# A change to a kernel

A Trainium2 kernel in raw Bass. Each change is traced through the code before it is run; then its result is given, and at the end why.

## The inputs

From the reference program:

~~~python
kernel_name = 'mk_macaron_d2_jaxref_r8_4e11c7'
~~~

The reference program's inputs, by name, type and shape:

~~~text
L0_attn_hidden_states: float32 [1, 1024, 512]
L0_attn_w_qkv: float32 [768, 512]
L0_attn_b_qkv: float32 [768]
L0_attn_w_dense: float32 [512, 512]
L0_attn_b_dense: float32 [512]
L0_ffn_gate_w: float32 [16, 512]
L0_ffn_bias: float32 [16]
L0_ffn_Wg: float32 [16, 256, 512]
L0_ffn_Wu: float32 [16, 256, 512]
L0_ffn_Wd: float32 [16, 512, 256]
L0_ffn_Sg: float32 [256, 512]
L0_ffn_Su: float32 [256, 512]
L0_ffn_Sd: float32 [512, 256]
L1_attn_Wqkv: float32 [512, 384]
L1_attn_bqkv: float32 [384]
L1_attn_Wo: float32 [128, 512]
L1_attn_bo: float32 [512]
L1_ffn_up: float32 [16, 32, 128]
L1_ffn_down: float32 [16, 128, 32]
L1_ffn_perm: int32 [512]
~~~

## The kernel

This version passes the check below. Parts that the changes do not touch are left out, as marked.

~~~python
from contextlib import ExitStack
import concourse.bass as bass
from concourse import mybir
ALU = mybir.AluOpType
ACT = mybir.ActivationFunctionType
AX = mybir.AxisListType
F32 = mybir.dt.float32
F32R = mybir.dt.float32r
BF16 = mybir.dt.bfloat16
I32 = mybir.dt.int32
U32 = mybir.dt.uint32
P = 128
S = 1024
H = 512
T = S // P
KT = H // P
CH = 512
NCH = S // CH
EPS = 1e-5
E = 16
TOPK = 4
# ... lines 22 to 25 left out
W_COLS = GU_COLS + IT * H
RING = 8
AHEAD = 6
IN_XN = 3
OUTS = 4
NB = (S * TOPK + E * (P - 1)) // P
RAW = 5
# ... lines 33 to 35 left out
ROW = H + E
HEADS, KV, HD = 32, 8, 16
QPK = HEADS // KV
# ... lines 39 to 58 left out
    def load_x(self, eng, rows, second=False):
# ... lines 60 to 131 left out
    def __init__(self, sem, name="norm", turned_only=False):
# ... lines 133 to 148 left out
        last = m.nc.tensor.transpose(bank[:, k * P:(k + 1) * P], m.xn[:, t, k * P:(k + 1) * P], m.ident[:, :])
# ... lines 150 to 167 left out
def moe_layer(m, name):
# ... lines 169 to 171 left out
    with ExitStack() as ctx:
        def sb(what, shape, dt=F32):
            return ctx.enter_context(nc.sbuf_tensor(f"{name}_{what}", shape, dt))
        def sem(what):
            return m.semaphore(f"{name}_{what}")
# ... lines 177 to 196 left out
        def load_raw(eng, slot, e):
            at = slot * W_COLS
            eng.dma_start(raw[:, at:at + GU_COLS], m.dram["w_gu"][e]).then_inc(raw_in[slot], 16)
            eng.dma_start(raw[:, at + GU_COLS:at + W_COLS], m.dram["w_down"][e]).then_inc(raw_in[slot], 16)
        with ExitStack() as part:
            def sb(what, shape, dt=F32):
                return part.enter_context(nc.sbuf_tensor(f"{name}_{what}", shape, dt))
            def pb(what, shape, dt=F32):
                return part.enter_context(nc.psum_tensor(f"{name}_{what}", shape, dt))
# ... lines 206 to 208 left out
            zeros = sb("zeros", [P, H])
# ... lines 210 to 227 left out
            before = sb("before", [P, P], BF16)
# ... lines 229 to 240 left out
            at, n_place, n_block = T * E * E, T * TOPK * P, T * TOPK * NB
# ... lines 242 to 398 left out
            def _(act):
# ... lines 400 to 404 left out
                def zt_hi_of(b, s):
# ... lines 406 to 408 left out
                    nc.scalar.copy(zt_hi[s][:, :], turn[s][:, 0:FI]).then_inc(zt_hi_done, 1)
                act.wait_ge(gate_in, 16)
                nc.scalar.copy(gate_hi[:, :, :], gate_raw[:, :, :]).then_inc(gate_hi_done, 1)
                parts = {T - 3: SHARED_PARTS[0:2], T - 2: SHARED_PARTS[2:4], T - 1: SHARED_PARTS[4:]}
                for t in range(T):
# ... lines 414 to 416 left out
                    for cols in parts.get(t, []):
                        nc.scalar.copy(w_hi[:, cols], shared[:, cols]).then_inc(w_hi_done, 1)
# ... lines 419 to 421 left out
                for t in range(T + 2):
                    if t < T:
                        silu_of(t, t % 2)
                    if t == 0:
                        act.wait_ge(score_turned, 1)
                        nc.scalar.copy(score[:, :, :], logits[0][:, 0:T * E].rearrange("p (t e) -> p t e", t=T)).then_inc(score_done, 1)
# ... lines 428 to 430 left out
            def _(dve):
# ... lines 432 to 440 left out
                def add(t, s):
                    dve.wait_ge(y_done, t + 1)
                    nc.vector.scalar_tensor_tensor(out=m.x[:, t, :], in0=y[s][:, :], scalar=0.5, in1=m.x[:, t, :],
                                                   op0=ALU.mult, op1=ALU.add).then_inc(x_done, 1)
# ... lines 445 to 457 left out
                def choose():
                    dve.wait_ge(compared, 2 * E - 1)
                    nc.vector.tensor_reduce(rank[:, :, :], beats[:, :, :, :], AX.X, ALU.add).then_inc(route, 1)
# ... lines 461 to 468 left out
                    nc.vector.tensor_reduce(total[:, :], chosen[:, :, :], AX.X, ALU.add).then_inc(route, 1)
                    dve.wait_ge(route, 4)
                    nc.vector.tensor_scalar(total[:, :], total[:, :], 1e-20, None, ALU.add).then_inc(route, 1)
# ... lines 472 to 477 left out
                def place_tokens():
# ... lines 479 to 482 left out
                    nc.vector.tensor_reduce(blocks[:, :], over[:, :, :], AX.X, ALU.add).then_inc(route, 1)
                    dve.wait_ge(route, 8)
                    nc.vector.scalar_tensor_tensor(out=ahead[:, :, :], in0=blocks[:, :].unsqueeze(1).broadcast_to([P, E, E]), scalar=1.0,
                                                   in1=tie[:, :].rearrange("p (a b) -> p a b", a=E),
                                                   op0=ALU.add, op1=ALU.mult).then_inc(route, 1)
                    dve.wait_ge(route, 9)
                    nc.vector.tensor_reduce(first[:, :], ahead[:, :, :], AX.X, ALU.add).then_inc(route, 1)
                    dve.wait_ge(route, 10)
                    nc.vector.scalar_tensor_tensor(out=place[:, :, :], in0=first[:, :].unsqueeze(1).broadcast_to([P, T, E]), scalar=float(P),
                                                   in1=counts[:, 0:T * E].rearrange("p (t e) -> p t e", t=T),
                                                   op0=ALU.mult, op1=ALU.add).then_inc(route, 1)
# ... lines 494 to 497 left out
                    nc.vector.tensor_reduce(slot[:, :, :], pick[:, :, :, :], AX.X, ALU.add).then_inc(route, 1)
# ... lines 499 to 506 left out
                    nc.vector.scalar_tensor_tensor(out=within[:, :, :], in0=block_f[:, :, :], scalar=-float(P), in1=slot[:, :, :],
                                                   op0=ALU.mult, op1=ALU.add).then_inc(within_done, 1)
# ... lines 509 to 523 left out
                def map_tokens():
# ... lines 525 to 527 left out
                    nc.vector.scalar_tensor_tensor(out=token_of[:, :], in0=logits[0][:, 0:NB], scalar=float(S), in1=padding[:, :],
                                                   op0=ALU.add, op1=ALU.add).then_inc(token_done, 1)
                def tables():
# ... lines 531 to 534 left out
                    nc.vector.tensor_reduce(expert_f[:, :], begun[:, :, :], AX.X, ALU.add).then_inc(route, 1)
# ... lines 536 to 540 left out
                    nc.vector.tensor_reduce(raw_f[:, :], begun_at[:, :, :], AX.X, ALU.add).then_inc(route, 1)
# ... lines 542 to 553 left out
                for c in range(NCH):
                    cols = slice(c * CH, (c + 1) * CH)
                    dve.wait_ge(sig_done, c + 1)
                    nc.vector.tensor_scalar(score_t[:, cols], score_t[:, cols], gate_bias[:, 0:1], None, ALU.add).then_inc(score_b, 1)
# ... lines 558 to 572 left out
def routed_blocks(m, name, sem, xn_rows, acc_rows, raw, raw_in, load_raw, down_w,
                  silu, z, zt_hi, zt_lo, token_of, expert_of, raw_at, first_of, gathered, rows_out):
    nc = m.nc
    with ExitStack() as ctx:
        def sb(what, shape, dt=F32):
            return ctx.enter_context(nc.sbuf_tensor(f"{name}_{what}", shape, dt))
        def pb(what, shape, dt=F32):
            return ctx.enter_context(nc.psum_tensor(f"{name}_{what}", shape, dt))
        out_rows = [m.xn[:, s, :] for s in range(OUTS)]
        xn_half = m.xn[:, OUTS:T, :].rearrange("p t h -> p (t h)")
        rows = [xn_half[:, s * ROW:(s + 1) * ROW] for s in range(IN_XN)] + m.in_spare
# ... lines 584 to 630 left out
        def _(sp):
# ... lines 632 to 652 left out
            if m.w_qkv is not None:
                sp.dma_start(m.w_qkv[:, :, :], m.dram["w_qkv"]).then_inc(m.early_in, 16)
            if m.tables is not None:
                sp.dma_start(perm_row_i[:, :], m.dram["perm"].rearrange("(a h) -> a h", a=1).broadcast_to([P, H])).then_inc(m.early_in, 16)
                sp.dma_start(perm_col_i[:, :], m.dram["perm_col"]).then_inc(m.early_in, 16)
                sp.dma_start(index_row[:, :], m.dram["index_row"].rearrange("(a h) -> a h", a=1).broadcast_to([P, H])).then_inc(m.early_in, 16)
                sp.dma_start(index_col[:, :], m.dram["index_col"]).then_inc(m.early_in, 16)
                sp.dma_start(m.tables.up[:, :, :], m.dram["up"]).then_inc(m.early_in, 16)
                sp.dma_start(m.tables.down[:, :, :], m.dram["down"]).then_inc(m.early_in, 16)
# ... lines 662 to 664 left out
        def _(pool):
            for b in range(-AHEAD, NB + 3):
# ... lines 667 to 672 left out
                if there(b - 3):
# ... lines 674 to 679 left out
                    pool.indirect_dma_start(acc_rows[a], bass.IndirectOffsetOnAxis(ap=token_of[:, b - 3:b - 2].bitcast(U32), axis=0),
                                            out_rows[(b - 3) % OUTS], None, compute_op=ALU.add).then_inc(scattered[a], 16)
        @block.tensor
        def _(pe):
            def step(b, c):
                s = c % 2
                if there(b):
                    at = pe.value_load(raw_at[0:1, bass.ds(b, 1)], min_val=0, max_val=(RAW - 1) * W_COLS)
# ... lines 688 to 727 left out
        def _(act):
            def step(b, c):
                s = c % 2
                if there(b + 1):
                    expert = act.value_load(expert_of[0:1, bass.ds(b + 1, 1)], min_val=1, max_val=E)
                    at = act.value_load(raw_at[0:1, bass.ds(b + 1, 1)], min_val=0, max_val=(RAW - 1) * W_COLS)
# ... lines 734 to 744 left out
                if there(b - 3):
# ... lines 746 to 749 left out
                    nc.scalar.copy(out_rows[(c - 3) % OUTS], y[1 - s][:, :]).then_inc(y_out, 1)
# ... lines 751 to 755 left out
                if there(b + 2):
# ... lines 757 to 759 left out
                    ks, tokens = halves(s)
                    nc.scalar.copy(m.xt_hi[:, ks, tokens], tx[s][:, PLAIN * P:KT * P].rearrange("p (k c) -> p k c", k=SPLIT)).then_inc(tx_hi, 1)
                if there(b - 1):
# ... lines 763 to 765 left out
                    nc.scalar.copy(zt_hi[1 - s][:, :], tz[1 - s][:, 0:FI]).then_inc(tz_hi, 1)
            run(act, step)
            if m.w_qkv is not None:
                act.wait_ge(m.early_in, 16)
                act.wait_ge(y_done, NB)
                for k in range(KT):
                    nc.scalar.copy(m.qkv_hi[:, k, :], m.w_qkv[:, k, :]).then_inc(m.early_half, 1)
# ... lines 773 to 776 left out
        def _(dve):
            def step(b, c):
# ... lines 779 to 781 left out
                if there(b + 1):
                    at = dve.value_load(raw_at[0:1, bass.ds(b + 1, 1)], min_val=0, max_val=(RAW - 1) * W_COLS)
# ... lines 784 to 795 left out
                if there(b + 2):
                    ks, tokens = halves(s)
                    dve.wait_ge(tx_hi, b + 3)
                    nc.vector.tensor_copy(xt_plain[s][:, :, :], tx[s][:, 0:PLAIN * P].rearrange("p (k c) -> p k c", k=PLAIN)).then_inc(tx_plain, 1)
                    nc.vector.tensor_tensor(m.xt_lo[:, ks, tokens], tx[s][:, PLAIN * P:KT * P].rearrange("p (k c) -> p k c", k=SPLIT),
                                            m.xt_hi[:, ks, tokens].bitcast(F32), ALU.subtract).then_inc(tx_lo, 1)
# ... lines 802 to 824 left out
def butterfly_layer(m, name, out):
    nc = m.nc
    HEADS, DH, M = 16, 32, 128
    QH = P // DH
    TC = CH // P
    with ExitStack() as ctx:
        def sb(what, shape, dt=F32):
            return ctx.enter_context(nc.sbuf_tensor(f"{name}_{what}", shape, dt))
        def pb(what, shape, dt=F32):
            return ctx.enter_context(nc.psum_tensor(f"{name}_{what}", shape, dt))
        def sem(what):
            return m.semaphore(f"{name}_{what}")
# ... lines 837 to 856 left out
        def _(sp):
            if out is None:
                sp.dma_start(w_raw[:, :, :], m.dram["w1_qkv"]).then_inc(m.early_in, 16)
                sp.dma_start(wo_raw[:, :], m.dram["w1_out"]).then_inc(m.early_in, 16)
                sp.dma_start(m.full.b_qkv[:, :], m.dram["b1_qkv"]).then_inc(m.early_in, 16)
                sp.dma_start(m.full.b_out[:, :], m.dram["b1_out"].rearrange("(a h) -> a h", a=1).broadcast_to([P, H])).then_inc(m.early_in, 16)
# ... lines 863 to 879 left out
        def _(pe):
# ... lines 881 to 908 left out
            for u in range(UNITS + 1):
# ... lines 910 to 912 left out
                if u < UNITS:
                    c, j = divmod(u, KT)
                    pe.wait_ge(io_read, u + 1)
                    for r in range(QH):
                        if u >= 1 and r % 2 == 0:
                            pe.wait_ge(gelu_done, 2 * u - 1 + r // 2)
                        rows = slice(DH * r, DH * (r + 1))
# ... lines 920 to 935 left out
        def _(act):
            for t in range(T):
                hi_tile(m, act, nm, dn[t % 2], t)
                if out is None and t == TC:
                    act.wait_ge(m.early_in, FULL_IN)
                    nc.scalar.copy(m.full.w_hi[:, :, :], w_raw[:, :, :]).then_inc(m.early_half, 1)
                    nc.scalar.copy(m.full.wo_hi[:, :], wo_raw[:, :]).then_inc(m.early_half, 1)
            for u in range(UNITS + 1):
# ... lines 944 to 949 left out
                if u >= 1:
                    c, j = divmod(u - 1, KT)
                    act.wait_ge(dn_done, u)
                    nc.scalar.copy(d_hi[:, j, c * CH:(c + 1) * CH], dn[(u - 1) % 2][:, :]).then_inc(d_hi_done, 1)
        @block.vector
        def _(dve):
            def read(n):
# ... lines 957 to 960 left out
                else:
                    t = n - UNITS
                    nc.vector.scalar_tensor_tensor(out=m.x[:, t, :], in0=io[n % 2][:, :], scalar=0.5, in1=m.x[:, t, :],
                                                   op0=ALU.mult, op1=ALU.add).then_inc(io_read, 1)
# ... lines 965 to 986 left out
def full_attention_layer(m, name):
# ... lines 988 to 990 left out
    with ExitStack() as ctx:
        def sb(what, shape, dt=F32):
            return ctx.enter_context(nc.sbuf_tensor(f"{name}_{what}", shape, dt))
        def pb(what, shape, dt=F32):
            return ctx.enter_context(nc.psum_tensor(f"{name}_{what}", shape, dt))
        def sem(what):
            return m.semaphore(f"{name}_{what}")
# ... lines 998 to 1002 left out
        top = sb("top", [P, T])
# ... lines 1004 to 1009 left out
        sc = [pb(f"sc{s}", [P, S]) for s in range(2)]
# ... lines 1011 to 1021 left out
        TC = CH // P
        PROJ = 3 * NCH
        Q, K, V = range(3)
        PAIR = 2 * P
# ... lines 1026 to 1035 left out
        def _(pool):
            pool.wait_ge(m.early_in, FULL_IN)
            wait_normal(m, pool, nm, T)
            nc.gpsimd.tensor_tensor(m.x[:, :, :], m.x[:, :, :], b_out[:, :].unsqueeze(1).broadcast_to([P, T, H]),
                                    ALU.add).then_inc(x_biased, 1)
            next_rstd(m, pool)
        @block.tensor
        def _(pe):
# ... lines 1044 to 1061 left out
            def scores(t):
                if t >= 2:
                    pe.wait_ge(prob_done, t - 1)
                rows = slice(t * P, (t + 1) * P)
# ... lines 1066 to 1078 left out
            def attend(h):
                pe.wait_ge(low_keys, 2 * h + 2)
                pe.wait_ge(high_keys, 2 * h + 2)
                at = h * PAIR % CH
# ... lines 1083 to 1086 left out
            def output(t):
# ... lines 1088 to 1093 left out
                rows = slice(t * P, (t + 1) * P)
                product(nc, out_bank(t), [(o_hi[:, rows], o_lo[:, rows], wo_hi[:, :], wo_lo[:, :])]).then_inc(y_done, 1)
# ... lines 1096 to 1116 left out
        def _(act):
# ... lines 1118 to 1138 left out
            def copy_low(t):
                act.wait_ge(pt_done, NCH * t + 1)
                nc.scalar.copy(weights[:, 0:TC, t * P:(t + 1) * P],
                               pt[:, 0:CH].rearrange("p (k c) -> p k c", k=TC)).then_inc(low_keys, 1)
            def upper(c):
                act.wait_ge(attended, (c + 1) * CH // PAIR)
                nc.scalar.copy(o_hi[:, c * CH:(c + 1) * CH], pj[c][:, :]).then_inc(o_hi_done, 1)
            act.wait_ge(vt_done, 1)
            nc.scalar.copy(v[:, 0:CH], pt[:, 0:CH]).then_inc(v_done, 1)
# ... lines 1148 to 1156 left out
        def _(dve):
            def lower_half(u):
# ... lines 1159 to 1162 left out
                cols = slice(c * CH, (c + 1) * CH)
                nc.vector.scalar_tensor_tensor(out=qk_lo[a][:, cols], in0=pj[u % 2][:, :], scalar=b_qkv[:, a:a + 1],
                                               in1=qk_hi[a][:, cols].bitcast(F32), op0=ALU.add, op1=ALU.subtract).then_inc(qk_read, 1)
            for t in range(TC + 1):
                lo_tile(m, dve, nm, sc[t % 2][:, 0:CH], t)
            dve.wait_ge(m.early_in, FULL_IN)
            for u in range(PROJ):
                if TC + 1 + u < T:
                    lo_tile(m, dve, nm, sc[(TC + 1 + u) % 2][:, 0:CH], TC + 1 + u)
                lower_half(u)
            def maximum(t):
                dve.wait_ge(sc_done, t + 1)
                nc.vector.tensor_reduce(top[:, t:t + 1], sc[t % 2][:, :], AX.X, ALU.max).then_inc(top_done, 1)
                dve.wait_ge(top_done, t + 1)
                nc.vector.tensor_scalar(bias[:, t:t + 1], top[:, t:t + 1], -SCALE, None, ALU.mult).then_inc(bias_done, 1)
# ... lines 1178 to 1181 left out
            def lower(c):
                dve.wait_ge(o_hi_done, c + 1)
                cols = slice(c * CH, (c + 1) * CH)
# ... lines 1185 to 1198 left out
            for t in range(T):
                dve.wait_ge(y_done, t + 1)
                nc.vector.scalar_tensor_tensor(out=m.x[:, t, :], in0=out_bank(t), scalar=inv_total[:, t:t + 1],
                                               in1=m.x[:, t, :], op0=ALU.mult, op1=ALU.add).then_inc(x_done, 1)
# ... lines 1203 to 1208 left out
def causal_attention_layer(m, name):
    nc = m.nc
    HD, KV, QPK = 16, 8, 4
    HEADS = KV * QPK
    SCALE = 1.0 / HD
    QK_ROWS = (KV + HEADS) * HD
    Q_PART = (0, 0, 1)
    K_PART = (0, 1, 0)
    MROWS = 2
# ... lines 1218 to 1223 stand in the diff
        def sem(what):
            return m.semaphore(f"{name}_{what}")
        parts_dram = nc.dram_tensor(f"{name}_parts", [2, QK_ROWS, S], F32, kind="Internal").ap()
        v_all = m.v_all
        ks = outer.enter_context(nc.sbuf_tensor(f"{name}_keys", [P, 2 * 2 * S], BF16))[:, :]
# ... lines 1229 to 1236 stand in the diff
            at = g % 2 * S
            for a, row in enumerate(rows):
                eng.dma_start(ks.bitcast(F32)[row:row + HD, at:at + S],
                              parts_dram[K_PART[a], g * HD:(g + 1) * HD, :]).then_inc(done, 16)
        def load_queries(eng, rows, g, done):
            at = g % 2 * QG
            for a, row in enumerate(rows):
                eng.dma_start(q_f[row:row + HD, at:at + QG].rearrange("d (h s) -> d h s", h=QPK),
                              parts_dram[Q_PART[a], KV * HD + g * QPK * HD:KV * HD + (g + 1) * QPK * HD, :].rearrange(
                                  "(h d) s -> d h s", h=QPK)).then_inc(done, 16)
        dense_in, wd_half, wd_ready, x_biased = sem("dense_in"), sem("wd_half"), sem("wd_ready"), sem("x_biased")
        with ExitStack() as ctx:
            def sb(what, shape, dt=F32):
                return ctx.enter_context(nc.sbuf_tensor(f"{name}_{what}", shape, dt))
            def pb(what, shape, dt=F32):
                return ctx.enter_context(nc.psum_tensor(f"{name}_{what}", shape, dt))
# ... lines 1253 to 1264 left out
            part = [sb(f"part{s}", [P, 2, CH], F32R) for s in range(NPB)]
            vt = sb("vt", [P, S])
            xp = [pb(f"xp{s}", [P, CH]) for s in range(2)]
            pj = [pb(f"pj{s}", [P, CH]) for s in range(2)]
# ... lines 1269 to 1275 stand in the diff
            v_read, vt_done, v_done = sem("v_read"), sem("vt_done"), sem("v_done")
            part_out = [sem(f"part_out{s}") for s in range(NPB)]
            FEATS = WQ // P
            UNITS = FEATS * NCH
            TURN = [n for n in range(UNITS) if n % FEATS < FEATS - 1]
            number = {n: r for r, n in enumerate(TURN)}
            KEYS = [r for r, n in enumerate(TURN) if n % FEATS == 0]
            QUERIES = [r for r, n in enumerate(TURN) if n % FEATS == 1]
            HALF_T = T // NCH
            def v_units(n):
                return (n + 1) // FEATS
            with nc.Block() as block:
                @block.sync
                def _(sp):
# ... lines 1290 to 1296 stand in the diff
                        row = j * P
                        sp.wait_ge(part_lo_done, r + 1)
                        sp.dma_start(parts_dram[:, row:row + P, c * CH:(c + 1) * CH].rearrange("a p s -> p a s"),
                                     part[r % NPB][:, :, :].bitcast(F32)).then_inc(part_out[r % NPB], 16)
# ... lines 1301 to 1317 left out
                def _(pool):
                    rstd_gpsimd(m, pool, nm)
                    for n in range(UNITS + 3):
                        if n - 1 in number:
# ... lines 1322 to 1325 left out
                            nc.gpsimd.tensor_tensor(turned[r % 2][:, :], with_cos[r % 2][:, :], with_sin[r % 2][:, :],
                                                    ALU.add).then_inc(turned_done, 1)
# ... lines 1328 to 1333 left out
                def _(pe):
                    def unit(n):
# ... lines 1336 to 1344 left out
                        cols = slice(c * CH, (c + 1) * CH)
                        feats = slice(j * P, (j + 1) * P)
# ... lines 1347 to 1376 left out
                def _(act):
                    def read(n):
# ... lines 1379 to 1383 left out
                                act.wait_ge(rot_done, r - 1)
                            nc.scalar.activation(q_hi[r % 2][:, :], pj[n % 2][:, :], ACT.Identity,
                                                 bias=b_qkv[:, j:j + 1]).then_inc(hi_done, 1)
                        else:
# ... lines 1388 to 1395 stand in the diff
                    for n in range(UNITS + 2):
                        if n < UNITS:
                            read(n)
# ... lines 1399 to 1403 left out
                        if n - 2 in number:
# ... lines 1405 to 1408 left out
                            nc.scalar.copy(part[r % NPB][:, 0, :], turned[r % 2][:, :]).then_inc(part_hi_done, 1)
                @block.vector
                def _(dve):
# ... lines 1412 to 1423 left out
                    def straight(n):
# ... lines 1425 to 1427 left out
                        nc.vector.scalar_tensor_tensor(out=q_lo[r % 2][:, :], in0=pj[n % 2][:, :], scalar=b_qkv[:, j:j + 1],
                                                       in1=q_hi[r % 2][:, :].bitcast(F32), op0=ALU.add,
# ... lines 1430 to 1432 left out
                        nc.vector.scalar_tensor_tensor(out=with_cos[r % 2][:, :], in0=pj[n % 2][:, :], scalar=b_qkv[:, j:j + 1],
                                                       in1=cos[:, c * CH:(c + 1) * CH], op0=ALU.add, op1=ALU.mult).then_inc(cos_done, 1)
# ... lines 1435 to 1440 left out
                    nc.vector.memset(v_all[:, :, :, HD + 1:2 * HD], 0.0).then_inc(v_init, 1)
                    nc.vector.memset(v_all[:, :, :, HD:HD + 1], 1.0).then_inc(v_init, 1)
# ... lines 1443 to 1467 left out
                    for c in range(NCH):
                        nc.vector.tensor_copy(v_all[:, c * (CH // P):(c + 1) * (CH // P), :, 0:HD],
                                              xp[c][:, :].rearrange("p (t g d) -> p t g d", t=CH // P, g=KV)).then_inc(v_done, 1)
        m.qkv_hi = m.qkv_lo = None
        with ExitStack() as ctx:
            def sb(what, shape, dt=F32):
                return ctx.enter_context(nc.sbuf_tensor(f"{name}_{what}", shape, dt))
            def pb(what, shape, dt=F32):
                return ctx.enter_context(nc.psum_tensor(f"{name}_{what}", shape, dt))
            wd_hi = outer.enter_context(nc.sbuf_tensor(f"{name}_wd_hi", [P, KT, H], F32R))
            wd_lo = outer.enter_context(nc.sbuf_tensor(f"{name}_wd_lo", [P, KT, H], F32R))
            BANKS = 3
            TC = CH // P
            v_now = sb("v_now", [P, T, 2 * HD])
# ... lines 1482 to 1489 stand in the diff
            prob = [sb(f"prob{s}", [P, QPK, CH]) for s in range(2)]
            out_t = sb("out_t", [P, CH])
            inv = sb("inv", [P, TC, QPK])
            sc = [pb(f"sc{s}", [P, CH]) for s in range(BANKS)]
            mx = [pb(f"mx{s}", [P, CH]) for s in range(BANKS)]
            po = pb("po", [P, CH])
            small = pb("small", [P, CH])
            small_f = small[:, :]
            mx_done, mx_read, neg_chain, neg_done, neg_turn, neg_read = (
# ... lines 1499 to 1505 stand in the diff
            NMU = len(MAX_UNITS)
            HALF0 = sum(t < TC for t, _, _ in MAX_UNITS)
            STEPS = [(0, kb) for kb in range(TC)] + [(1, half * TC + kb) for kb in range(TC) for half in range(2)]
# ... lines 1509 to 1515 stand in the diff
                @block.sync
                def _(sp):
                    def load(rows, g, done):
                        sp.wait_ge(done, 16 * LOADS * g)
                        load_keys(sp, rows, g, done)
# ... lines 1521 to 1527 stand in the diff
                        if g == KT // 2:
                            sp.wait_ge(wd_ready, KT // 2)
                            sp.dma_start(wd_raw[:, :, :], m.dram["w_dense"][:, KT // 2:KT, :]).then_inc(dense_in, 16)
                        if g + 2 < KV:
                            sp.wait_ge(mx_done, (g + 1) * NMU)
                            load(IN_MAXIMA, g + 2, for_maxima_in)
                @block.gpsimd
                def _(pool):
# ... lines 1536 to 1543 stand in the diff
                        if some(gn * NCH + h - 1):
                            pool.wait_ge(neg_turn, gn * NCH + h - 1)
                        nc.gpsimd.tensor_copy(neg_parts[h][:, :, 0, :], neg[:, :, :]).then_inc(neg_chain, 1)
                        k += 1
# ... lines 1548 to 1550 left out
                    def put_maxima(gn, h):
                        pool.wait_ge(neg_read, gn * NCH + h + 1)
                        for a in range(MROWS):
                            pool.dma_start(q_f[MAX_AT + a:MAX_AT + a + 1, gn % 2 * QG:(gn % 2 + 1) * QG].rearrange(
                                "a (h s) -> a h s", h=QPK)[:, :, h * CH:(h + 1) * CH],
                                neg_turned[h][a * QPK:(a + 1) * QPK, :]).then_inc(neg_in[h], 16)
# ... lines 1557 to 1560 left out
                    def mask(g, u):
                        c, kb = STEPS[u]
                        o = kb * P - c * CH
                        pool.wait_ge(exp_done, g * (NS * QPK) + ((u + 1) * QPK + BANKS))
                        nc.gpsimd.affine_select(prob[u % 2][:, :, o:o + P], prob[u % 2][:, :, o:o + P], [[0, QPK], [1, P]],
                                                ALU.is_ge, 0.0, base=0, channel_multiplier=-1).then_inc(masked, 1)
                    def prepare_dense(g):
# ... lines 1568 to 1571 left out
                        if g < KT:
                            raw = wd_raw[:, g % (KT // 2), :]
                            nc.gpsimd.tensor_copy(wd_hi[:, g, :], raw).then_inc(wd_half, 1)
                            pool.wait_ge(wd_half, g + 1)
                            nc.gpsimd.tensor_tensor(wd_lo[:, g, :], raw, wd_hi[:, g, :].bitcast(F32),
# ... lines 1577 to 1582 stand in the diff
                        for u in range(NS):
                            if u in DIAGONAL:
                                mask(g, u)
                            if u == 1 and not first:
                                put_maxima(g, 1)
                            if u == C0 - 1 and more:
                                split_maxima(g + 1, 0)
                            if u == C0 + 2 and more:
# ... lines 1591 to 1598 stand in the diff
                    put_maxima(0, 1)
                    for g in range(KV):
                        group(g, g == 0, g < KV - 1)
                @block.tensor
                def _(pe):
                    def maximum(gn, i):
                        t, kc, h = MAX_UNITS[i]
                        mu = gn * NMU + i
                        if i == 0:
                            pe.wait_ge(for_maxima_in, (gn + 1) * 16 * LOADS)
                        if some(mu - (BANKS - 1)):
                            pe.wait_ge(mx_read, mu - (BANKS - 1))
# ... lines 1611 to 1618 stand in the diff
                            pe.wait_ge(neg_read, gn * NCH + h)
                        for u in range(TC):
                            last = nc.tensor.transpose(small[0:MROWS * QPK, u * P:(u + 1) * P],
                                                       neg_parts[h][:, u, :, :].rearrange("p a h -> p (a h)").bitcast(F32), m.ident[:, :])
                        last.then_inc(neg_turn, 1)
                    def scores(g, u, h):
                        c, kb = STEPS[u]
                        pe.wait_ge(exp_done, g * (NS * QPK) + (u * QPK + h + 1))
                        o = max(0, kb * P - c * CH)
# ... lines 1628 to 1634 stand in the diff
                        if u in DIAGONAL:
                            pe.wait_ge(masked, g * len(DIAGONAL) + (DIAGONAL.index(u) + 1))
                        else:
                            pe.wait_ge(exp_done, g * (NS * QPK) + ((u + 1) * QPK + BANKS))
# ... lines 1639 to 1643 left out
                        for h in range(QPK):
                            last = nc.tensor.matmul(po[2 * HD * h:2 * HD * (h + 1), o:CH], v_now[:, kb, :],
# ... lines 1646 to 1652 left out
                    def group(g, first, more):
                        for u in range(NS):
                            if u == 0:
                                pe.wait_ge(for_scores_in, (g + 1) * 16 * LOADS)
                            if u == 0 or u == C0:
                                pe.wait_ge(neg_in[STEPS[u][0]], g * (16 * MROWS) + 16 * MROWS)
                            for h in range(QPK):
                                scores(g, u, h)
                                if more:
# ... lines 1662 to 1672 left out
                            if u == C0 + 1 and more:
                                pe.wait_ge(ctx_done, g * NCH + 1)
                                turn_maxima(g + 1, 0)
                            if u == C0 + 4:
                                if more:
                                    pe.wait_ge(neg_read, g * NCH + NCH + 1)
                                else:
                                    pe.wait_ge(ctx_done, g * NCH + 1)
# ... lines 1681 to 1692 stand in the diff
                    pe.wait_ge(ctx_done, KV * NCH)
                    turn_output(KV - 1, 1)
                @block.scalar
                def _(act):
                    def read_maxima(gn, h):
                        act.wait_ge(neg_turn, gn * NCH + h + 1)
                        if not isinstance(gn, int) or gn:
                            act.wait_ge(neg_in[h], gn * (16 * MROWS))
                        nc.scalar.copy(neg_turned[h][:, :], small[0:MROWS * QPK, 0:CH]).then_inc(neg_read, 1)
                    def read_output(g, c):
                        act.wait_ge(pv_done, g * NS + ((C0, NS)[c] + 1))
                        act.wait_ge(out_turn, g * NCH + (c + 1))
                        nc.scalar.copy(out_t[:, :], po[:, :]).then_inc(po_read, 1)
                    def group(g, first, more):
                        for u in range(NS):
# ... lines 1708 to 1711 left out
                            for h in range(QPK):
                                act.wait_ge(sc_done, g * (NS * QPK) + (u * QPK + h + 1))
                                nc.scalar.activation(prob[u % 2][:, h, o:CH], sc[(u * QPK + h) % BANKS][:, o:CH], ACT.Exp,
# ... lines 1715 to 1721 left out
                            if u == C0 + 2 and more:
                                read_maxima(g + 1, 0)
                    nc.scalar.activation(warm[:, :], m.ident[0:1, 0:1], ACT.Exp).then_inc(exp_done, BANKS)
# ... lines 1725 to 1727 left out
                    with act.Fori(1, KV - 1) as g:
                        group(g, False, True)
                    group(KV - 1, False, False)
                    read_output(KV - 1, 1)
                @block.vector
                def _(dve):
                    def maximum(gn, i):
                        t, kc, h = MAX_UNITS[i]
                        w = min(CH, (t + 1) * P - kc * CH)
                        if i == 0 and some(gn):
                            dve.wait_ge(neg_done, gn * NCH - 1)
# ... lines 1739 to 1753 stand in the diff
                        nc.vector.reciprocal(inv[:, :, :], o[:, :, :, HD]).then_inc(inv_done, 1)
                        dve.wait_ge(inv_done, g * NCH + c + 1)
                        nc.vector.tensor_tensor(m.xn[:, c * TC:(c + 1) * TC, bass.ds(g * (QPK * HD), QPK * HD)].rearrange(
                            "p t (h d) -> p t h d", h=QPK), o[:, :, :, 0:HD],
                            inv[:, :, :].unsqueeze(3).broadcast_to([P, TC, QPK, HD]), ALU.mult).then_inc(ctx_done, 1)
                    def group(g, first, more):
                        for u in range(NS):
                            if more:
                                for i in range(UPS):
                                    maximum(g + 1, UPS * u + i)
                            if u == 3 and not first:
# ... lines 1765 to 1775 stand in the diff
        with ExitStack() as ctx:
            def sb(what, shape, dt=F32):
                return ctx.enter_context(nc.sbuf_tensor(f"{name}_{what}", shape, dt))
            def pb(what, shape, dt=F32):
                return ctx.enter_context(nc.psum_tensor(f"{name}_{what}", shape, dt))
# ... lines 1781 to 1784 left out
            with nc.Block() as block:
                @block.tensor
                def _(pe):
                    pe.wait_ge(wd_ready, KT)
                    for t in range(T + 1):
                        if t < T:
                            transpose_tile(m, pe, cm, xp[t % 2], t, ready=False)
                        if t >= 1:
# ... lines 1793 to 1795 left out
                            rows = slice((t - 1) * P, t * P)
                            product(nc, yp[(t - 1) % 2][:, :], [(m.xt_hi[:, k, rows], m.xt_lo[:, k, rows], wd_hi[:, k, :],
# ... lines 1798 to 1803 left out
                def _(dve):
                    def finish(t):
                        dve.wait_ge(y_done, t + 1)
                        nc.vector.tensor_tensor(m.x[:, t, :], yp[t % 2][:, :], m.x[:, t, :], ALU.add).then_inc(x_done, 1)
# ... lines 1808 to 1821 left out
        self.both = sb("gather_spread", [P, 2 * KT, H], F32R)
# ... lines 1823 to 1834 left out
def program(nc, m_in, out, stages):
# ... lines 1836 to 1841 left out
    m.dram = m_in
    layers = {"moe": moe_layer, "causal": causal_attention_layer, "full": full_attention_layer}
    with ExitStack() as ctx:
        def sb(what, shape, dt=F32):
            return ctx.enter_context(nc.sbuf_tensor(what, shape, dt))
# ... lines 1847 to 1865 left out
        with nc.Block() as block:
# ... lines 1867 to 1871 left out
            def _(sp):
                sp.dma_start(m.ident[:, :], m.dram["identity"]).then_inc(ident_in, 16)
# ... lines 1874 to 1878 left out
        for n, stage in enumerate(stages):
            if stage == "moe" and stages[n + 1] == "causal":
                m.v_all = early.enter_context(nc.sbuf_tensor("v_all", [P, T, KV, 2 * HD], F32))
                m.ks = early.enter_context(nc.sbuf_tensor("ks", [P, KV * S], BF16))
                m.w_qkv = m.ks[:, 0:2 * KT * WQ].bitcast(F32).rearrange("p (k w) -> p k w", k=KT)
                split = ExitStack()
                m.qkv_hi, m.qkv_lo = (split.enter_context(nc.sbuf_tensor(f"qkv_{half}{n}", [P, KT, WQ], F32R)) for half in ("hi", "lo"))
# ... lines 1886 to 1902 left out
def layout(inputs):
    import numpy as np
    f = np.ascontiguousarray
    i = {k: np.asarray(v) for k, v in inputs.items()}
# ... lines 1907 to 1910 left out
    gate = np.concatenate([i["L0_ffn_Sg"][None], i["L0_ffn_Wg"]])
    up = np.concatenate([i["L0_ffn_Su"][None], i["L0_ffn_Wu"]])
    down = np.concatenate([i["L0_ffn_Sd"][None], i["L0_ffn_Wd"]])
    gu = np.concatenate([gate, up], axis=1).transpose(0, 2, 1)
    d["w_gu"] = f(gu.reshape(NE, KT, P, 2 * FI).transpose(0, 2, 1, 3).reshape(NE, P, GU_COLS))
    d["w_down"] = f(down.transpose(0, 2, 1).reshape(NE, IT, P, H).transpose(0, 2, 1, 3).reshape(NE, P, IT * H))
    router = np.zeros((H, P), np.float32)
# ... lines 1918 to 1923 left out
    w = np.concatenate([w[:, qpk].reshape(-1, H), w[:, :qpk].reshape(-1, H), w[:, qpk + 1].reshape(-1, H)])
    b = np.concatenate([b[:, qpk].reshape(-1), b[:, :qpk].reshape(-1), b[:, qpk + 1].reshape(-1)])
# ... lines 1926 to 1937 left out
    d["identity"] = np.eye(P, dtype=np.float32)
    lower = (np.arange(E)[None, :] < np.arange(E)[:, None]).astype(np.float32)
    d["tie"] = f(np.broadcast_to(lower.reshape(1, -1), (P, E * E)))
    raw_at = np.arange(E) % RAW * W_COLS
    d["route"] = np.concatenate([P * np.arange(1, T), P * np.arange(T) - S, np.arange(TOPK),
                                 np.diff(raw_at, prepend=0)]).astype(np.float32)
    d["index_row"] = np.arange(H, dtype=np.float32)
    d["index_col"] = f(np.arange(H, dtype=np.float32).reshape(KT, P).T)
    inv_freq = np.float32(1) / np.power(np.float32(1e6), np.arange(0, hd, 2, dtype=np.float32) / np.float32(hd))
    angle = inv_freq.astype(np.float32)[:, None] * np.arange(S, dtype=np.float32)[None, :]
    d["cos"] = f(np.tile(np.cos(angle), (2 * P // hd, 1)).astype(np.float32))
    d["sin"] = f(np.tile(np.sin(angle), (2 * P // hd, 1)).astype(np.float32))
    swap = np.zeros((P, P), np.float32)
    for o in range(P):
        if o % hd < hd // 2:
            swap[o + hd // 2, o] = -1
# ... lines 1954 to 1962 stand in the diff
    import concourse.bacc as _bacc
    from concourse import mybir as _mybir
    from concourse.bass_utils import run_bass_kernel_spmd as _run
# ... lines 1966 to 1970 left out
    out = nc.dram_tensor("out", (S, H), _mybir.dt.from_np(_np.dtype("float32")), kind="ExternalOutput").ap()
# ... lines 1972 to 1974 left out
~~~

## The check

Each version is built for the chip and then run in the instruction-level simulator with its race detector on. The run must end, and the outputs must be finite and agree with the reference within bounds. A version can fail by a data race, a semaphore race, a deadlock, NaN or inf, wrong values, a read of memory that it has not written, or a refusal by the build. The simulator fills memory that was never written with NaN and refuses most reads of bytes that still belong to an earlier tile.

## Change 1, to the kernel above

~~~diff
--- before.py
+++ after.py
@@ -1218,6 +1218,8 @@
     MAX_AT = 2 * HD
     SCORE_ROWS = slice(0, 3 * HD + MROWS)
     MAXIMA_ROWS = slice(64, 64 + 3 * HD)
+    MASK_ROWS = slice(64, P)
+    ALL_ROWS = slice(0, 64 + 3 * HD)
     IN_SCORES = (0, HD, 2 * HD + MROWS)
     IN_MAXIMA = (64, 64 + HD, 64 + 2 * HD)
     with ExitStack() as outer:
@@ -1229,8 +1231,8 @@
         QG = QPK * S
         LOADS = 2 * len(Q_PART)
         qs = outer.enter_context(nc.sbuf_tensor(f"{name}_qs", [P, 2 * 2 * QG], BF16))
-        no_later = outer.enter_context(nc.sbuf_tensor(f"{name}_no_later", [P, CH], F32))
-        no_later_in = sem("no_later_in")
+        mask_q, mask_k = (outer.enter_context(nc.sbuf_tensor(f"{name}_mask_{what}", [P, 2, P], BF16)) for what in ("q", "k"))
+        mask_ready = sem("mask_ready")
         q_f, q_r, k_r = qs[:, :].bitcast(F32), qs[:, :].bitcast(F32R), ks.bitcast(F32R)
         for_scores_in, for_maxima_in, ones_done = sem("for_scores_in"), sem("for_maxima_in"), sem("ones_done")
         def load_keys(eng, rows, g, done):
@@ -1269,7 +1271,8 @@
             rot = [pb(f"rot{s}", [P, CH]) for s in range(2)]
             nm = NormSems(sem, turned_only=m.have_stats)
             c_in, swap_done, v_init = sem("c_in"), sem("swap_done"), sem("v_init")
-            swap_in = sem("swap_in")
+            swap_in, mask_in = sem("swap_in"), sem("mask_in")
+            mask_raw = sb("mask_raw", [P, 2, 2, P])
             pj_done, hi_done, lo_done, cos_done, rot_done, sin_done = (
                 sem("pj_done"), sem("hi_done"), sem("lo_done"), sem("cos_done"), sem("rot_done"), sem("sin_done"))
             turned_done, part_hi_done, part_lo_done = sem("turned_done"), sem("part_hi_done"), sem("part_lo_done")
@@ -1290,7 +1293,6 @@
                     sp.dma_start(b_qkv[:, :], m.dram["b_qkv"]).then_inc(c_in, 16)
                     sp.dma_start(cos[:, :], m.dram["cos"]).then_inc(c_in, 16)
                     sp.dma_start(sin[:, :], m.dram["sin"]).then_inc(c_in, 16)
-                    sp.dma_start(no_later[:, :], m.dram["later"]).then_inc(no_later_in, 16)
                     m.clear_stale(sp)
                     for r, n in enumerate(TURN):
                         c, j = divmod(n, FEATS)
@@ -1388,8 +1390,13 @@
                             nc.scalar.activation(vt[:, c * CH:(c + 1) * CH], pj[n % 2][:, :], ACT.Identity,
                                                  bias=b_qkv[:, j:j + 1]).then_inc(v_read, 1)
                     act.dma_start(swap_raw[:, :], m.dram["swap"]).then_inc(swap_in, 16)
+                    for n, what in enumerate(("identity", "later")):
+                        act.dma_start(mask_raw[MASK_ROWS, n, :, :], m.dram[what].rearrange("(a p) k -> p a k", a=2)).then_inc(mask_in, 16)
                     act.wait_ge(swap_in, 16)
                     nc.scalar.copy(swap[:, :], swap_raw[:, :]).then_inc(swap_done, 1)
+                    act.wait_ge(mask_in, 32)
+                    nc.scalar.copy(mask_q[MASK_ROWS, :, :], mask_raw[MASK_ROWS, 0, :, :]).then_inc(mask_ready, 1)
+                    nc.scalar.copy(mask_k[MASK_ROWS, :, :], mask_raw[MASK_ROWS, 1, :, :]).then_inc(mask_ready, 1)
                     for t in range(HALF_T + 1):
                         hi_tile(m, act, nm, xp[t % 2], t)
                     act.wait_ge(c_in, 48)
@@ -1482,8 +1489,8 @@
             wd_raw = sb("wd_raw", [P, KT // 2, H])
             b_out = sb("b_out", [P, H])
             warm = sb("warm", [1, 1])
-            top = sb("top", [P, T, QPK])
-            top_low = sb("top_low", [P, TC, QPK])
+            top = sb("top", [P, NCH, T, QPK])
+            best = sb("best", [P, TC, QPK])
             neg = sb("neg", [P, TC, QPK])
             neg_parts = [sb(f"neg_parts{h}", [P, TC, MROWS, QPK], F32R) for h in range(NCH)]
             neg_turned = [sb(f"neg_turned{h}", [MROWS * QPK, CH]) for h in range(NCH)]
@@ -1499,7 +1506,7 @@
                 sem("mx_done"), sem("mx_read"), sem("neg_chain"), sem("neg_done"), sem("neg_turn"), sem("neg_read"))
             neg_in = [m.gpsimd_dma_semaphore(f"neg_in{h}", KV * MROWS * 16)[0] for h in range(NCH)]
             sc_done, exp_done, v_ready, pv_done = sem("sc_done"), sem("exp_done"), sem("v_ready"), sem("pv_done")
-            masked = sem("masked")
+            masked, best_done, upper_zero = sem("masked"), sem("best_done"), sem("upper_zero")
             po_read, out_turn, inv_done, ctx_done = sem("po_read"), sem("out_turn"), sem("inv_done"), sem("ctx_done")
             MAX_UNITS = [(t, kc, h) for c in range(NCH) for t in range((c + 1) * TC - 1, c * TC - 1, -1)
                          for kc in range(c + 1) for h in range(QPK)]
@@ -1509,7 +1516,6 @@
             NS = len(STEPS)
             UPS = NMU // NS
             C0 = TC
-            LEAST = -3e38
             NEG_OPS = (2, 2)
             DIAGONAL = [u for u, (c, kb) in enumerate(STEPS) if kb >= c * TC]
             with nc.Block() as block:
@@ -1521,7 +1527,9 @@
                         load_queries(sp, rows, g, done)
                     sp.dma_start(wd_raw[:, :, :], m.dram["w_dense"][:, 0:KT // 2, :]).then_inc(dense_in, 16)
                     sp.dma_start(b_out[:, :], m.dram["b_dense"].rearrange("(a h) -> a h", a=1).broadcast_to([P, H])).then_inc(dense_in, 16)
+                    sp.wait_ge(ones_done, 3)
                     for g in range(KV - 1):
+                        sp.wait_ge(neg_in[1], 16 * MROWS * (g + 1))
                         if g:
                             sp.wait_ge(sc_done, g * NS * QPK)
                         load(IN_SCORES, g + 1, for_scores_in)
@@ -1536,8 +1544,12 @@
                     def split_maxima(gn, h):
                         base = gn * sum(NEG_OPS) + sum(NEG_OPS[:h])
                         k = 0
-                        pool.wait_ge(mx_read, gn * NMU + (NMU if h else HALF0))
-                        source = top[:, h * TC:(h + 1) * TC, :]
+                        if h:
+                            pool.wait_ge(best_done, gn + 1)
+                            source = best[:, :, :]
+                        else:
+                            pool.wait_ge(mx_read, gn * NMU + HALF0)
+                            source = top[:, 0, 0:TC, :]
                         nc.gpsimd.tensor_scalar(neg[:, :, :], source, -1.0, None, ALU.mult).then_inc(neg_chain, 1)
                         k += 1
                         pool.wait_ge(neg_chain, base + k)
@@ -1577,6 +1589,11 @@
                                                     ALU.subtract).then_inc(wd_ready, 1)
                         nc.gpsimd.tensor_tensor(m.x[:, g, :], m.x[:, g, :], b_out[:, :], ALU.add).then_inc(x_biased, 1)
                     def group(g, first, more):
+                        if not more:
+                            pool.wait_ge(mx_done, KV * NMU)
+                            pool.wait_ge(masked, (KV - 1) * len(DIAGONAL))
+                            nc.gpsimd.memset(ks.bitcast(F32)[64:P, S:2 * S], 0.0).then_inc(upper_zero, 1)
+                            pool.wait_ge(upper_zero, 1)
                         if not first:
                             split_maxima(g, 1)
                         values(g)
@@ -1591,8 +1608,11 @@
                                 put_maxima(g + 1, 0)
                             if u == C0 + 3:
                                 prepare_dense(g)
+                    nc.gpsimd.memset(ks.bitcast(F32)[MAX_AT:64, S:2 * S], 0.0).then_inc(ones_done, 1)
+                    nc.gpsimd.memset(q_f[MAX_AT:64, QG:2 * QG], 0.0).then_inc(ones_done, 1)
+                    pool.wait_ge(ones_done, 2)
                     nc.gpsimd.memset(ks.bitcast(F32)[MAX_AT:MAX_AT + MROWS, :], 1.0).then_inc(ones_done, 1)
-                    pool.wait_ge(ones_done, 1)
+                    pool.wait_ge(ones_done, 3)
                     split_maxima(0, 0)
                     put_maxima(0, 0)
                     split_maxima(0, 1)
@@ -1611,8 +1631,14 @@
                         w = min(CH, (t + 1) * P - kc * CH)
                         at = gn % 2 * QG + h * S + t * P
                         key = gn % 2 * S + kc * CH
-                        nc.tensor.matmul(mx[i % BANKS][:, 0:w], q_r[MAXIMA_ROWS, at:at + P], k_r[MAXIMA_ROWS, key:key + w],
-                                         start=True, stop=True).then_inc(mx_done, 1)
+                        diagonal = t * P < (kc + 1) * CH
+                        last = nc.tensor.matmul(mx[i % BANKS][:, 0:w], q_r[MAXIMA_ROWS, at:at + P], k_r[MAXIMA_ROWS, key:key + w],
+                                                start=True, stop=not diagonal)
+                        if diagonal:
+                            nc.tensor.matmul(mx[i % BANKS][:, w - P:w], mask_q[MASK_ROWS, 0, :], mask_k[MASK_ROWS, 0, :], start=False, stop=False)
+                            last = nc.tensor.matmul(mx[i % BANKS][:, w - P // 2:w], mask_q[MASK_ROWS, 1, :],
+                                                    mask_k[MASK_ROWS, 1, P // 2:P], start=False, stop=True)
+                        last.then_inc(mx_done, 1)
                     def turn_maxima(gn, h):
                         pe.wait_ge(neg_done, gn * NCH + h + 1)
                         if not isinstance(gn, int) or gn * NCH + h >= 1:
@@ -1628,7 +1654,10 @@
                         b = (u * QPK + h) % BANKS
                         key = g % 2 * S + kb * P
                         at = g % 2 * QG + h * S + c * CH
-                        nc.tensor.matmul(sc[b][:, o:CH], k_r[SCORE_ROWS, key:key + P], q_r[SCORE_ROWS, at + o:at + CH],
+                        rows = ALL_ROWS if g == KV - 1 and u else SCORE_ROWS
+                        if g == KV - 1 and u == 1 and h == 0:
+                            pe.wait_ge(upper_zero, 1)
+                        nc.tensor.matmul(sc[b][:, o:CH], k_r[rows, key:key + P], q_r[rows, at + o:at + CH],
                                          start=True, stop=True).then_inc(sc_done, 1)
                     def values(g, u):
                         c, kb = STEPS[u]
@@ -1681,12 +1710,13 @@
                                 turn_output(g, 0)
                     pe.sem_inc(pv_done, 1)
                     pe.sem_inc(out_turn, 1)
+                    pe.wait_ge(mask_ready, 2)
                     for i in range(NMU):
                         maximum(0, i)
                         if i == HALF0 + 1:
                             turn_maxima(0, 0)
                     turn_maxima(0, 1)
-                    pe.wait_ge(ones_done, 1)
+                    pe.wait_ge(ones_done, 3)
                     for g in range(KV):
                         group(g, g == 0, g < KV - 1)
                     values(KV - 1, NS - 1)
@@ -1739,15 +1769,10 @@
                         if i == HALF0 and some(gn):
                             dve.wait_ge(neg_done, gn * NCH)
                         dve.wait_ge(mx_done, gn * NMU + (i + 1))
-                        found = mx[i % BANKS][:, 0:w]
-                        if t * P >= (kc + 1) * CH:
-                            nc.vector.tensor_reduce(top_low[:, t - TC, h:h + 1], found, AX.X, ALU.max).then_inc(mx_read, 1)
-                            return
-                        if kc:
-                            dve.wait_ge(mx_read, gn * NMU + (i - QPK + 1))
-                        least = top_low[:, t - TC, h:h + 1] if kc else LEAST
-                        nc.vector.tensor_tensor_reduce(found, found, no_later[:, CH - w:CH], 1.0, least, ALU.add, ALU.max,
-                                                       top[:, t, h:h + 1]).then_inc(mx_read, 1)
+                        nc.vector.tensor_reduce(top[:, kc, t, h:h + 1], mx[i % BANKS][:, 0:w], AX.X, ALU.max).then_inc(mx_read, 1)
+                    def later_best(gn):
+                        dve.wait_ge(mx_read, gn * NMU + NMU)
+                        nc.vector.tensor_tensor(best[:, :, :], top[:, 0, TC:T, :], top[:, 1, TC:T, :], ALU.max).then_inc(best_done, 1)
                     def normalise(g, c):
                         dve.wait_ge(out_turn, g * NCH + (c + 2))
                         o = small_f.rearrange("p (t h d) -> p t h d", t=TC, h=QPK)
@@ -1765,11 +1790,13 @@
                                 normalise(g - 1, 1)
                             if u == C0 + 5:
                                 normalise(g, 0)
+                        if more:
+                            later_best(g + 1)
                     dve.sem_inc(po_read, 1)
                     dve.sem_inc(ctx_done, 1)
-                    dve.wait_ge(no_later_in, 16)
                     for i in range(NMU):
                         maximum(0, i)
+                    later_best(0)
                     for g in range(KV):
                         group(g, g == 0, g < KV - 1)
                     normalise(KV - 1, 1)
@@ -1954,9 +1981,8 @@
         else:
             swap[o - hd // 2, o] = 1
     d["swap"] = swap
-    later = np.zeros((P, CH), np.float32)
-    later[:, CH - P:] = np.where(np.arange(P)[None, :] > np.arange(P)[:, None], np.float32(-1e30), np.float32(0))
-    d["later"] = later
+    later = np.where(np.arange(P)[None, :] > np.arange(P)[:, None], np.float32(-1e30), np.float32(0))
+    d["later"] = f(later)
     return d
 def kernel(**inputs):
     import numpy as _np
~~~

### Trace

1. The hunks in order.
- Constants: `MASK_ROWS` = 64:128, `ALL_ROWS` = 0:112. With HD=16 and MROWS=2, MAX_AT=32, score rows are 0:50 and maxima rows 64:112.
- `no_later` (2 KiB per partition) gives way to `mask_q` and `mask_k`, bf16 [P,2,P], 512 B each, with `mask_ready`.
- First block: `mask_raw` (2 KiB), `mask_in`; the sync load of "later" goes; the scalar queue loads identity and later and copies them to bf16.
- Second block: `top` becomes [P,2,8,4]; `best` replaces `top_low`; `best_done` and `upper_zero` are new; `LEAST` goes.
- Sync: waits on `ones_done` 3 and on `neg_in[1]`.
- Pool: new source in `split_maxima`, memsets of slot 1, a late memset of rows 64:128.
- Tensor: mask matmuls into `mx`; `ALL_ROWS` in the last group; new waits.
- Vector: a plain max reduce and `later_best`; the `no_later_in` wait goes.
- Host: `later` becomes [128,128].

2. Mask loading. `rearrange("(a p) k -> p a k", a=2)` of [128,128] gives [64,2,128], and `mask_raw[MASK_ROWS, n, :, :]` is also [64,2,128]. Two DMAs raise `mask_in` to 32 and the copies follow `act.wait_ge(mask_in, 32)`, so both must have landed completely. Each copy adds 1 to `mask_ready`, and PE waits for 2. Rows 0:63 of the masks stay unwritten, but both matmul operands use `MASK_ROWS`, so those bytes are never read.

3. Does the mask product give the right matrix? Half a=0 gives sum over p of I[p,m]·later[p,n], which is later[m,n] for m<64 and zero for other m. Half a=1 gives rows m>=64, where later is nonzero only for n>m>=64; the code writes only columns `w - P // 2:w` with `mask_k[.., 1, P // 2:P]`. Every product is finite, since -1e30 fits bf16 and 0·(-1e30) is 0. The sum is the full causal block.

4. Is it put at the right columns? `diagonal = t * P < (kc + 1) * CH`. For t=3, kc=0: w=512, mask at 384:512, keys 384..511, correct. For t=0: w=128, mask at 0:128. For t=4, kc=0: 512<512 is false, no mask, w=512. For t=4, kc=1: w=128, mask at 0:128, which is keys 512..639. For t=7, kc=1: w=512, mask at 384:512. All right.

5. Accumulation. The first matmul has `start=True` over columns 0:w and 128 output partitions, so bits are cleared in the bank and set for 0:w. The Trainium skill's PSUM page says a later matmul without the first flag adds where the bit is set; both mask matmuls lie inside 0:w. Both kinds start at row 64 (K=48 and K=64), the same row half of the array, so no two different row tiles write one `mx` bank. The same bank is reused three units later behind `mx_read`. `last.then_inc(mx_done, 1)` is on the final matmul; the TensorE page says matmuls complete in program order. Operand types are bf16 on both sides within each mask matmul, with fp32 output.

6. Vector maxima. `top[:, kc, t, h:h+1]` gets a reduce of 0:w. MAX_UNITS holds 16 units for c=0 and 32 for c=1, so NMU=48, HALF0=16, NS=12, UPS=4. `best` reads `top[:, 0, TC:T]` and `top[:, 1, TC:T]`; both are written by the c=1 units (kc 0 and 1). `top[:, 1, 0:TC]` stays unwritten; is it read? The pool reads only `top[:, 0, 0:TC, :]`, so no. `later_best` waits `mx_read` at 48·(gn+1), the semaphore the same-engine read after write needs.

7. Overwrites. Group gn's first units touch `top[:,0,0:TC]` after `neg_done` reaches 2gn-1, when the pool's half-0 split of gn-1 is over. From i=16 the wait is 2gn, after the half-1 split, which has read `best`; the next write of `best` comes after that. The old value of `best` and the upper `top` are therefore both free.

8. Could `best_done` create a cycle? `split_maxima(g, 1)` at the start of pool group g formerly waited for all `mx_read` of g; vector finishes those at the end of its group g-1, and `later_best(g)` follows directly with no further foreign wait. For g=0 it runs before the groups, and the pool has only done half 0. No new edge back to the pool appears.

9. Slot 1 memsets. `ks[32:64, S:2S]` and `q_f[32:64, QG:2QG]` are zeroed, then `ones_done` 2 is waited, then ones go to rows 32:34, making 3. Group 0 loads go to slot 0 and maxima loads to rows 64 up, so they are disjoint. The first score load into slot 1 is group 1, behind `sp.wait_ge(ones_done, 3)`. Puts into slot 1 come later on the pool's own queue, after `pool.wait_ge(ones_done, 3)`. Loads overwrite 34:50, ones stay at 32:34, zeros remain in 50:64. Start 32 with 32 rows and 64 with 64 rows stay inside regular quadrant bounds.

10. The sync wait `neg_in[1]` at 32·(g+1). For g=0 it is met by `put_maxima(0, 1)` before the pool groups. For g>=1 it is met at pool u=1 of group g, whose chain needs `best_done` g+1, maxima of g in PE group g-1, and maxima loads of g issued at sync iteration g-2. Scores g+1 are needed only in PE group g+1, and maxima g+2 in the same group. At g=2 the sync waits `wd_ready` 2 and reloads `wd_raw`; the pool needs that at u=7 of group 2, after its put at u=1. No cycle.

11. Last group. The pool waits `mx_done` 384 (all maxima, so rows 64:112 of slot 1 are no longer read; 7%2=1) and `masked` 56, its own. It zeroes `ks[64:128]` of slot 1 and sets `upper_zero`. PE waits for that at u=1, h=0; u=0 uses 0:50. Does the pool need PE work beyond that point? `mx_done` ends in PE group 6, and the masks of group 6 need exponentials of group 6 scores. None lies behind `upper_zero`. `g == KV - 1` works because PE uses `for g in range(KV)`.

12. Are all 112 rows finite there? Keys: 0:32 and 34:50 loaded, 32:34 ones, 50:64 zero, 64:112 zero. Queries: 0:50 loaded or put, 50:64 zero, 64:112 the group 7 maxima queries, which no later load overwrites and which were complete before the maxima ran. Extra products are zero, so the scores keep their value.

13. Space. The first block grows by 1 KiB net (mask_q, mask_k and mask_raw are 3 KiB against 2 KiB); the second shrinks by almost 1 KiB. The total cannot be formed from the printed lines. Other users of "later" are not printed.

14. Weighing. No fault was found. The riskiest new access is the 112-row score read over slot 1, closed by `pe.wait_ge(upper_zero, 1)` and the `ones_done` 3 wait before the slot 1 loads. Remaining doubt is the 1 KiB in the first block and unprinted lines. The forecast is a pass.

Verdict before the run: it passes the check (chance of passing: 83 in 100).

### Result

The version passed the check. It also gave the right result on a Trainium2 chip.

## Why change 1 passed

A near version failed with a data race:

~~~text
RaceCondition: Serialization hazard (Pool instruction with Q7 core 4 writing SBUF partitions 64-79 then Pool instruction with Q7 core 0 writing SBUF partitions 64-79): the earlier instruction is Pool instruction #335 and engine Pool is only synchronized with Pool instructions through #334 when the current instruction issues; two Q7 cores both reading, or both writing, the same 16 SBUF partitions at the same time can corrupt data and hang the Pool engine (seen on trn2 hardware). Make the Pool engine wait for the earlier instruction's completion before it issues the current one.
Earlier instruction:
[cut]
~~~

From that version to this one:

~~~diff
--- before.py
+++ after.py
@@ -1592,5 +1592,7 @@
                         if not more:
                             pool.wait_ge(mx_done, KV * NMU)
+                            pool.wait_ge(masked, (KV - 1) * len(DIAGONAL))
                             nc.gpsimd.memset(ks.bitcast(F32)[64:P, S:2 * S], 0.0).then_inc(upper_zero, 1)
+                            pool.wait_ge(upper_zero, 1)
                         if not first:
                             split_maxima(g, 1)
~~~

The place most likely to break is the new memset in the last Pool group, `nc.gpsimd.memset(ks.bitcast(F32)[64:P, S:2 * S], 0.0)`. Pool cores are counted from an operand's start partition, so here core 0 writes partitions 64-79. Pool operands starting at partition 0, such as `prob[u % 2][:, :, o:o + P]`, give those partitions to core 4.

The near version's message states the rule: two Q7 cores writing the same 16 partitions need the earlier instruction's completion first. The Trainium skill agrees that consecutive Pool instructions are no barrier between cores. The message shows core 4 then core 0 on 64-79, with the later one at start 64: the memset. The pair is not named; the earlier one is likely `mask(6, 11)`, the last diagonal step of group 6.

`pool.wait_ge(masked, (KV - 1) * len(DIAGONAL))` asks for 7 × 8 = 56 completed masks, which covers it. `pool.wait_ge(upper_zero, 1)` guards the other side, before `split_maxima(g, 1)` writes `neg` from partition 0. No run of a version lacking only that second wait is shown.

The values stay right because PE waits for `upper_zero` before its 112-row read.

The trace in hindsight. Step 11 met the deciding line but counted the `masked` wait only as "its own" and asked only about the maxima reads and deadlock; the core hazard was never raised, and the wait on `upper_zero` by the Pool itself went unexamined. Step 14 ranked the 112-row read as riskiest; its close holds.

Step 10 is false for g=1: "maxima loads of g issued at sync iteration g-2". The loop's `load(IN_MAXIMA, g + 2, for_maxima_in)` begins with group 2, so group 1's loads must come from unprinted lines.

Steps 7 and 10 lean on left-out lines for `neg_done` and the first loads. The build settles the space doubt of step 13.

To carry over. When an added Pool instruction starts at a partition other than its Pool neighbours' start, check that the Pool engine waits for completion both before and after it wherever their partitions overlap, even if the buffers differ.
